# A change to a kernel

A Trainium2 kernel in raw Bass. Each change is traced through the code before it is run; then its result is given, and at the end why.

## The inputs

From the reference program:

~~~python
kernel_name = 'mk_prb_d1_jaxref_r4_6976b7'
~~~

The reference program's inputs, by name, type and shape:

~~~text
L0_attn_x: float32 [4, 2048, 256]
L0_attn_Wq: float32 [256, 1024]
L0_attn_Wk: float32 [256, 1024]
L0_attn_Wv: float32 [256, 512]
L0_attn_conv_q: float32 [1024, 4]
L0_attn_conv_k: float32 [1024, 4]
L0_attn_conv_v: float32 [512, 4]
L0_attn_Wb: float32 [256, 8]
L0_attn_Wa: float32 [256, 8]
L0_attn_A_log: float32 [8]
L0_attn_dt_bias: float32 [8]
L0_attn_Wg: float32 [256, 512]
L0_attn_norm_w: float32 [64]
L0_attn_Wo: float32 [512, 256]
L0_ffn_Wg: float32 [256, 8]
L0_ffn_W1: float32 [8, 256, 512]
L0_ffn_b1: float32 [8, 512]
L0_ffn_W2: float32 [8, 512, 256]
L0_ffn_b2: float32 [8, 256]
~~~

## The kernel

This version passes the check below. Parts that the changes do not touch are left out, as marked.

~~~python
from contextlib import ExitStack
import concourse.bass as bass
from concourse import mybir
ALU = mybir.AluOpType
ACT = mybir.ActivationFunctionType
F32 = mybir.dt.float32
BF16 = mybir.dt.bfloat16
I32 = mybir.dt.int32
AX_X = mybir.AxisListType.X
P = 128
GROUP = 4
GT = GROUP * P
D = 256
DC = D // P
# ... lines 15 to 17 left out
H = 8
DK = 128
DV = 64
TAPS = 4
QKV = 2 * H + H * DV // P
VC = H * DV // P
SMALL = E + 2 * H
NEG = -30000.0
# ... lines 26 to 28 left out
LANES = 4
CT = P // LANES
LT = GROUP * CT
NSTAT = 4 + LANES
WIDE = 128
def bc(ap, axis, n):
    ap = ap.unsqueeze(axis)
    shape = list(ap.shape)
    shape[axis] = n
    return ap.to_broadcast(shape)
def col(t, i):
    return t[:, bass.ds(i, 1)]
def build(nc, x, Wq, Wk, Wv, cq, ck, cv, Wb, Wa, A_log, dt_bias, Wg, norm_w, Wo, Wr, W1, b1, W2, b2, out):
    B, T, _ = x.shape
    N = B * T
    NT = N // P
    NG = N // GT
    MT = 2 * NT + E
    xf = x.rearrange("b t d -> (b t) d")
    of = out.rearrange("b t d -> (b t) d")
    xn_d = nc.dram_tensor("xn_rows", [N, D], F32, kind="Internal").ap()
# ... lines 50 to 52 left out
    yg_d = nc.dram_tensor("expert_out", [MT * P, D], F32, kind="Internal").ap()
    stat_d = nc.dram_tensor("token_stats", [P, NT, NSTAT, H], F32, kind="Internal").ap()
    dims = (B, T, N, NT, NG, MT)
    with ExitStack() as ctx:
        def sb(name, shape, dt=F32):
            return ctx.enter_context(nc.sbuf_tensor(name, shape, dt))
        keep = {
            "ident": sb("ident", [P, P]), "tri_q": sb("tri_q", [P, CT]), "tri_gt": sb("tri_gt", [P, P]),
# ... lines 61 to 66 left out
        attention_params = {
            "wqkv": sb("att_wqkv", [P, DC, QKV * P]), "wg": sb("att_wg", [P, DC, H * DV]), "wo": sb("att_wo", [P, VC, D]),
            "cw": sb("att_cw", [P, QKV, TAPS]), "nw": sb("att_nw", [P, 1]),
            "loaded": ctx.enter_context(nc.semaphore("att_params")),
        }
        attention_sources = (
            [(attention_params["wqkv"][:, :, a * P:b * P], w.rearrange("(c p) n -> p c n", p=P)) for a, b, w in
             ((0, H, Wk), (H, H + VC, Wv), (H + VC, QKV, Wq))]
            + [(attention_params["cw"][:, a:b, :], w.rearrange("(c p) k -> p c k", p=P)) for a, b, w in
               ((0, H, ck), (H, H + VC, cv), (H + VC, QKV, cq))]
            + [(attention_params["wg"][:, :, :], Wg.rearrange("(c p) n -> p c n", p=P)),
               (attention_params["wo"][:, :, :], Wo.rearrange("(c p) n -> p c n", p=P)),
               (attention_params["nw"][0:DV, :], norm_w.rearrange("(n a) -> n a", a=1)),
               (attention_params["nw"][DV:P, :], norm_w.rearrange("(n a) -> n a", a=1))])
        with ExitStack() as expert_ctx:
            def load(name, shape, source):
                return (expert_ctx.enter_context(nc.sbuf_tensor("moe_" + name, shape, F32)), source,
                        expert_ctx.enter_context(nc.semaphore("moe_loaded_" + name)))
            expert_params = (
                load("w1", [P, E, DC, HID], W1.rearrange("e (c p) n -> p e c n", p=P)),
                load("w2", [P, E, HC, D], W2.rearrange("e (c p) n -> p e c n", p=P)),
                load("b1r", [E * HC, P], b1.rearrange("e (c p) -> (e c) p", p=P)),
                load("b2b", [P, E, D], b2.rearrange("(o e) n -> o e n", o=1).to_broadcast([P, E, D])),
# ... lines 90 to 93 left out
def norm_and_route(nc, keep, dims, xf, Wr, Wb, Wa, A_log, dt_bias, xn_d, xnT_d, ids_d, stat_d, expert_params):
    B, T, N, NT, NG, MT = dims
    ident, tri_q, tri_gt, ones = keep["ident"], keep["tri_q"], keep["tri_gt"], keep["ones"]
    slot, wtop, tile_expert, tile_row = keep["slot"], keep["wtop"], keep["tile_expert"], keep["tile_row"]
    NI = NG // 2
    TI = 2 * GROUP
    CHOOSE, PLACE = 12, 6
    with ExitStack() as ctx:
        def sb(name, shape, dt=F32):
            return ctx.enter_context(nc.sbuf_tensor("route_" + name, shape, dt))
        def sem(name):
            return ctx.enter_context(nc.semaphore("route_" + name))
# ... lines 106 to 109 left out
        x_in = sb("x_in", [P, 2, GROUP, D])
        xn = sb("xn", [P, 2, GROUP, D])
# ... lines 112 to 145 left out
        x_v = xf.rearrange("(l g a t) d -> l g t a d", l=LANES, a=GROUP, t=CT)
        xn_v = xn_d.rearrange("(g a p) d -> g p a d", a=GROUP, p=P)
        NCONST = 15 + 2 * (LANES - 1) + LANES
        counts = {}
        @block.sync
        def _(sp):
            sp.dma_start(w_small[:, :, 0:E], Wr.rearrange("(c p) e -> p c e", p=P)).then_inc(params, 16)
            sp.dma_start(w_small[:, :, E:E + H], Wb.rearrange("(c p) e -> p c e", p=P)).then_inc(params, 16)
            sp.dma_start(w_small[:, :, E + H:SMALL], Wa.rearrange("(c p) e -> p c e", p=P)).then_inc(params, 16)
            sp.dma_start(alog[:, :], A_log.rearrange("(a h) -> a h", a=1).to_broadcast([P, H])).then_inc(params, 16)
            sp.dma_start(dtb[:, :], dt_bias.rearrange("(a h) -> a h", a=1).to_broadcast([P, H])).then_inc(params, 16)
            with sp.Fori(0, NG // 2) as i:
                for par in range(2):
                    g = 2 * i + par
                    sp.wait_ge(xn_made, 4 * g + 4)
                    for l in range(LANES):
                        sp.dma_start(x_in[CT * l:CT * l + CT, par], x_v[l, bass.ds(g, 1)].rearrange("o t a d -> (o t) a d")).then_inc(x_loaded[par], 16)
        @block.gpsimd
        def _(pool):
# ... lines 165 to 187 left out
            for l in range(LANES):
                r = slice(CT * l, CT * l + CT)
                if l + 1 < LANES:
                    pool.memset(tri_le[r, CT * l + CT:P], 0.0).then_inc(consts, 1)
                if l:
                    pool.memset(tri_gt[r, 0:CT * l], 0.0).then_inc(consts, 1)
                pool.tensor_copy(tri_q[r, :], tri_le[r, r]).then_inc(consts, 1)
# ... lines 195 to 222 left out
        def _(dve):
# ... lines 224 to 227 left out
            def normalise(i, par):
                g = 2 * i + par
                dve.wait_ge(x_loaded[par], 16 * LANES * i + 16 * LANES)
# ... lines 231 to 237 left out
                nc.vector.tensor_scalar(var_eps[:, par], mv[:, par, :, 1], LN_EPS, None, ALU.add).then_inc(ve_done, 1)
            def scale(i, par):
# ... lines 240 to 246 left out
                V.tensor_scalar(sharp[:, :], sharp[:, :], -0.5, 1.5, ALU.mult, ALU.add).then_inc(rstd_done, 1)
# ... lines 248 to 265 left out
            rw = bc(rank_w[:, :], 1, TI)
            def choose_two(i):
# ... lines 268 to 275 left out
                for hot, top, source in ((first_hot, top1, logit), (second_hot, top2, others[:, :, :])):
# ... lines 277 to 279 left out
                    link(V.tensor_tensor(marked[:, :, :], source, bc(best, 2, E), op=ALU.is_equal))
                    link(V.tensor_tensor(marked[:, :, :], marked[:, :, :], rw, op=ALU.mult))
                    link(V.tensor_reduce(pick[:, :], marked[:, :, :], op=ALU.max, axis=AX_X))
                    link(V.tensor_tensor(mine, marked[:, :, :], bc(pick[:, :], 2, E), op=ALU.is_equal))
                    if hot is first_hot:
                        link(V.scalar_tensor_tensor(out=others[:, :, :], in0=mine, scalar=-3.0e38, in1=logit, op0=ALU.mult, op1=ALU.add))
                link(V.tensor_tensor(picked[:, :, :], first_hot[:, bass.ds(TI * i, TI), :], second_hot[:, bass.ds(TI * i, TI), :], op=ALU.add))
                assert n[0] == CHOOSE
            def place_two(i):
# ... lines 289 to 294 left out
                link(V.tensor_tensor(place[:, :, :], psR[:, 0, 0:TI * E].rearrange("p (t e) -> p t e", e=E), bc(taken[:, :], 1, TI), op=ALU.add))
                link(V.tensor_tensor(taken[:, :], psR[:, 1, 0:E], taken[:, :], op=ALU.add))
# ... lines 297 to 300 left out
                for k, work in enumerate((marked, others)):
                    V.tensor_reduce(spot[:, these, k], work[:, :, :], op=ALU.add, axis=AX_X).then_inc(placed, 1)
# ... lines 303 to 337 left out
            link(V.tensor_scalar(beyond[:, :], taken[:, :], part[:, 0:1], None, ALU.add))
# ... lines 339 to 342 left out
            link(V.tensor_scalar(tot[:, :], tot[:, :], float(P - 1), None, ALU.add))
# ... lines 344 to 347 left out
            link(V.tensor_tensor_scan(out=end[:, :], data0=tiles_f[:, :], data1=zer8[:, :], initial=0.0, op0=ALU.add, op1=ALU.add))
            link(V.tensor_scalar(room[:, :], tiles_f[:, :], -float(P), float(N + P), ALU.mult, ALU.add))
            link(V.tensor_tensor(jcmp[0:1, :, :], bc(jt[0:1, :], 2, E), bc(end[0:1, :], 1, MT), op=ALU.is_ge))
            link(V.tensor_reduce(jsum[0:1, :], jcmp[0:1, :, :], op=ALU.add, axis=AX_X))
            link(V.tensor_scalar(jsum[0:1, :], jsum[0:1, :], float(E - 1), None, ALU.min))
            link(V.tensor_copy(tile_expert[0:1, :], jsum[0:1, :]))
            link(V.tensor_tensor(jrow[0:1, :, :], jcmp[0:1, :, :], bc(room[0:1, :], 1, MT), op=ALU.mult))
            link(V.tensor_reduce(jsum[0:1, :], jrow[0:1, :, 0:E - 1], op=ALU.add, axis=AX_X))
            link(V.scalar_tensor_tensor(out=jsum[0:1, :], in0=jt[0:1, :], scalar=float(P), in1=jsum[0:1, :], op0=ALU.mult, op1=ALU.add))
            link(V.tensor_scalar(jcmp[0:1, :, 0], jcmp[0:1, :, E - 1], -1.0, 1.0, ALU.mult, ALU.add))
# ... lines 358 to 361 left out
            for k, hot in enumerate((first_hot, second_hot)):
                link(V.tensor_tensor(big[k][:, :, :], hot[:, :, :], bc(base[:, :], 1, NT), op=ALU.mult))
                link(V.tensor_reduce(r1[k][:, :], big[k][:, :, :], op=ALU.add, axis=AX_X))
                link(V.tensor_tensor(r1[k][:, :], spot[:, :, k], r1[k][:, :], op=ALU.add))
                link(V.tensor_copy(slot[:, :, k], r1[k][:, :]))
            dve.wait_ge(a_step, 1)
            link(V.tensor_scalar(total[:, :], second[:, :], 1.0, None, ALU.add))
# ... lines 369 to 372 left out
            link(V.tensor_tensor(a_in[:, :, :], lg[:, :, E + H:SMALL], bc(dtb[:, :], 1, NT), op=ALU.add))
# ... lines 374 to 377 left out
            link(V.tensor_scalar(s[:, :, :], u[:, :, :], 2.0, None, ALU.add))
# ... lines 379 to 381 left out
            link(V.tensor_scalar(acc[:, :, :], s2[:, :, :], 1.0 / 17, 1.0 / 15, ALU.mult, ALU.add))
            for k in (13, 11, 9, 7, 5, 3, 1):
                link(V.tensor_tensor(acc[:, :, :], acc[:, :, :], s2[:, :, :], op=ALU.mult))
                link(V.tensor_scalar(acc[:, :, :], acc[:, :, :], 1.0 / k, None, ALU.add))
            link(V.tensor_tensor(acc[:, :, :], acc[:, :, :], s[:, :, :], op=ALU.mult))
            link(V.tensor_scalar(a_in[:, :, :], a_in[:, :, :], 0.0, None, ALU.max))
            link(V.scalar_tensor_tensor(out=acc[:, :, :], in0=acc[:, :, :], scalar=2.0, in1=a_in[:, :, :], op0=ALU.mult, op1=ALU.add))
            link(V.scalar_tensor_tensor(out=stat[:, :, 1, :], in0=acc[:, :, :], scalar=-1.0, in1=bc(expa[:, :], 1, NT), op0=ALU.mult, op1=ALU.mult))
            g_at = n[0]
            link(V.tensor_scalar(pos[:, :, :], pos[:, :, :], 1.0, None, ALU.add))
# ... lines 392 to 396 left out
        def _(act):
# ... lines 398 to 401 left out
            def store(i, par, more):
# ... lines 403 to 407 left out
                nc.scalar.activation(xnT[:, par, 0], psT[:, par, 0], ACT.Copy).then_inc(xnT_done, 1)
                if more:
# ... lines 410 to 426 left out
            for k in range(2 + LANES):
# ... lines 428 to 431 left out
            act.wait_ge(a_step, 6 + LANES)
            act.dma_start(stat_d, stat[:, :, :, :]).then_inc(stat_stored, 16)
            act.wait_ge(stat_stored, 16)
            for par in range(2):
                act.wait_ge(rows_stored[par], 8 * NG + 16)
            for par in range(2):
                act.wait_ge(cols_stored[par], 8 * NG + 16)
        @block.tensor
        def _(pe):
# ... lines 441 to 447 left out
            def columns_logits(i, par):
# ... lines 449 to 451 left out
                for c in range(DC):
                    for a in range(GROUP):
                        last = nc.tensor.transpose(psT[:, par, c, :].rearrange("p (l a t) -> p a l t", l=LANES, a=GROUP)[:, a],
# ... lines 455 to 458 left out
                for a in range(GROUP):
                    for c in range(DC):
                        for l in range(LANES):
                            last = nc.tensor.matmul(psL[CT * l:CT * l + CT, par, a * SMALL:(a + 1) * SMALL],
                                                    xnT[:, par, c, LT * l + CT * a:LT * l + CT * a + CT],
                                                    w_small[:, c, :], start=(c == 0), stop=(c == DC - 1), tile_position=(0, CT * l))
# ... lines 465 to 484 left out
            for l, dst in enumerate((psL[:, 0], psL[:, 1], psT[:, 0, 0], psT[:, 0, 1])):
                r = slice(CT * l, CT * l + CT)
                nc.tensor.matmul(dst[:, 0:NT * H], ones[r, :], stat[r, :, 1, :], start=True, stop=True, tile_position=(CT * l, 0)).then_inc(mm_step, 1)
def experts(nc, keep, dims, expert_params, xn_d, ids_d, yg_d, attention_sources, attention_loaded):
    B, T, N, NT, NG, MT = dims
    ident, tile_expert, tile_row = keep["ident"], keep["tile_expert"], keep["tile_row"]
    last_row = E * (N + P) - P
    with ExitStack() as ctx:
        def sb(name, shape, dt=F32):
            return ctx.enter_context(nc.sbuf_tensor("moe_" + name, shape, dt))
        def pair(name):
            return [ctx.enter_context(nc.psum_tensor(f"moe_{name}{i}", [P, 512], F32)) for i in range(2)]
        def sem(name):
            return ctx.enter_context(nc.semaphore("moe_" + name))
        (w1, _, w1_loaded), (w2, _, w2_loaded), (b1r, _, b1_loaded), (b2b, _, b2_loaded) = expert_params
        ids = sb("ids", [P, 2, 16], I32)
        xt = sb("xt", [P, 2, D]); xT = sb("xT", [P, 2, DC, P])
        b1T = sb("b1T", [P, E * HC])
        w1s = sb("w1s", [P, 2, DC, HID]); hT = sb("hT", [P, 2, HC, P]); y = sb("y", [P, 2, D])
# ... lines 504 to 531 left out
        def _(sp):
            def load_ids(q, par):
                sp.dma_start(ids[:, par], ids_d[tile_slots(sp, 2 * q + par), 0:16]).then_inc(ids_loaded[par], 16)
            for par in range(2):
                load_ids(0, par)
            for tile, source in attention_sources:
                sp.dma_start(tile, source).then_inc(attention_loaded, 16)
            with sp.Fori(1, MT // 2) as q:
                for par in range(2):
                    sp.wait_ge(x_loaded[par], 16 * q)
# ... lines 542 to 567 left out
        def _(act):
# ... lines 569 to 571 left out
            nc.scalar.activation(b1T[:, :], psY[1][:, 0:E * HC], ACT.Copy).then_inc(b1_kept, 1)
            act.wait_ge(b1_kept, 1)
            def step(cur, nxt, prev):
                if nxt:
# ... lines 576 to 579 left out
                    nc.scalar.activation(xT[:, par], psX[par][:, 0:D].rearrange("p (c n) -> p c n", c=DC), ACT.Copy).then_inc(xT_done, 1)
# ... lines 581 to 591 left out
        def _(dve):
# ... lines 593 to 596 left out
            def step(cur, nxt, prev):
# ... lines 598 to 603 left out
                if prev:
# ... lines 605 to 610 left out
                    nc.vector.tensor_tensor(y[:, par], psY[par][:, 0:D], b2b[:, bass.ds(e, 1), :].rearrange("p o n -> p (o n)"), op=ALU.add).then_inc(y_done, 1)
            steps(dve, step)
        @block.tensor
        def _(pe):
# ... lines 615 to 622 left out
            def step(cur, nxt, prev):
# ... lines 624 to 642 left out
                if prev:
# ... lines 644 to 648 left out
                    for c in range(HC):
                        last = nc.tensor.matmul(psY[par][:, 0:D], hT[:, par, c], w2[:, bass.ds(e, 1), c].rearrange("p o n -> p (o n)"),
# ... lines 651 to 654 left out
def attention(nc, keep, dims, loaded_params, NPARAM, xf, xnT_d, yg_d, stat_d, of):
    B, T, N, NT, NG, MT = dims
    ident, tri_q, tri_gt = keep["ident"], keep["tri_q"], keep["tri_gt"]
    U = GROUP * H
    HU = U // 2
    PAIRS = QKV // 2
    KP = H // 2
    VP = VC // 2
    INVERT = 9 + 2 * 30
    HV = H * DV
    DONE = 16 * LANES
    assert U == 32 and CT == 32 and B == LANES and T == NG * LT
    with ExitStack() as ctx:
# ... lines 668 to 679 stand in the diff
        nk = sb("nk", [P, U]); knorm = sb("knorm", [P, U])
        nq_rows = sb("nq_rows", [P, GROUP, CT]); nq = sb("nq", [P, GROUP, CT])
        qg = sb("qg", [P, 2, H, CT])
# ... lines 683 to 693 stand in the diff
        pS = ctx.enter_context(nc.psum_tensor("att_psS", [P, 2, 512], F32))
        pD, pE = pS[:, 0], pS[:, 1]
        norm_bank = pB[:, 1, 0:P]
        names = {
            "tensor": "proj_ready gate_ready norms_mm dexp_ready kk_ready qk_ready vtr_ready ktok_ready "
                      "ks_ready s_read w_ready aw_ready sup_ready otr_ready wo_ready",
            "scalar": "tap3_done tails_done silu_done sq_ready gate_done dec_done ktok_done w_spread t2_done oT_done",
            "vector": "tap taps_done norm_read nq_done nk_done kk_used qk_used vr_done elim "
                      "ks_scaled r_done o_sum s_half s_done ss_done o2_done o3_done acc1_done acc2_done fin_done",
# ... lines 703 to 711 left out
        masks = ctx.enter_context(nc.semaphore("att_masks"))
# ... lines 713 to 716 left out
        def wait(eng, name, count):
            if not isinstance(count, int) or count + CREDIT > 0:
                eng.wait_ge(s[name], count + CREDIT)
# ... lines 720 to 735 left out
        def by_lane(ap):
            return ap.rearrange("p (l t) -> p l t", l=LANES)
        def pair_by_lane(ap):
            return ap.rearrange("p h (l t) -> p h l t", l=LANES)
        def lane_rows(l):
            return slice(CT * l, CT * l + CT)
        def lane_cols(l, c):
            return slice(P * c + CT * l, P * c + CT * l + CT)
        def chunk_cols(c):
            return slice(P * c, P * c + P)
        def xt_cols(l, c):
            return slice(LT * l + CT * c, LT * l + CT * c + CT)
        def heads(ap):
            return ap.rearrange("p (h v) -> p h v", h=H)
        def token_bank(c):
            return pE if c % 2 else pD
        def gate_bank(c):
# ... lines 753 to 758 stand in the diff
            first()
            for m in range(NG - 1):
                scan(m, m % 2, m + 1)
            scan(NG - 1, 1, None)
        x_v = xf.rearrange("(l g a t) d -> l g t a d", l=LANES, a=GROUP, t=CT)
        out_v = of.rearrange("(l n t) d -> l n t d", l=LANES, t=CT)
        @block.sync
        def _(sp):
            def load_columns(m):
                wait(sp, "proj_ready", PAIRS * m)
                wait(sp, "gate_ready", GROUP * m)
                sp.dma_start(xt[:, :, :], xnT_d[:, :, bass.ds(m * GT, GT)]).then_inc(xt_loaded, 16)
            def load_stats(m, par):
                wait(sp, "ktok_done", 2 * GROUP * (m - 1))
                wait(sp, "t2_done", GROUP * (m - 1))
                wait(sp, "ks_scaled", GROUP * (m - 1))
                wait(sp, "sd_done", GROUP * (m - 1))
                sp.dma_start(mst[:, par], stat_d[:, bass.ds(m * GROUP, GROUP), :, :]).then_inc(mst_loaded, 16)
            def load_rows(m):
                wait(sp, "fin_done", GROUP * m)
                for q in out_stored:
                    sp.wait_ge(q, 2 * DONE * m + DONE)
# ... lines 781 to 787 stand in the diff
                load_columns(0)
                load_stats(0, 0)
            def scan(m, par, f):
                load_rows(m)
# ... lines 792 to 798 stand in the diff
                sp.wait_ge(q, 2 * DONE * NG + DONE)
        @block.tensor
        def _(pe):
            credits(pe, "tensor")
            pe.wait_ge(params, 16 * NPARAM)
            MM, TR = nc.tensor.matmul, nc.tensor.transpose
            def project(m, j):
# ... lines 806 to 810 left out
                elif j == KP:
# ... lines 812 to 815 left out
                    wait(pe, "oT_done", GROUP * m - 1)
                elif j == KP + 1:
                    wait(pe, "kk_used", 2 * m + 2)
                else:
                    wait(pe, "taps_done", PAIRS * m + j - 1)
                for h in range(2):
                    for c in range(DC):
                        last = MM(pair_bank(m, j)[:, h, :], wqkv[:, c, (2 * j + h) * P:(2 * j + h + 1) * P], xt[:, c, :], start=(c == 0), stop=(c == DC - 1))
                last.then_inc(s["proj_ready"], 1)
            def project_gate(m, c):
# ... lines 826 to 832 stand in the diff
                    wait(pe, "gate_done", GROUP * m + 3)
                for d in range(DC):
                    for l in range(LANES):
                        last = MM(gate_bank(c)[lane_rows(l), :], xt[:, d, xt_cols(l, c)], wg[:, d, :], start=(d == 0), stop=(d == DC - 1),
                                  tile_position=(0, CT * l))
                last.then_inc(s["gate_ready"], 1)
            def norms(m, i):
# ... lines 840 to 842 left out
                for h in (2 * i, 2 * i + 1):
                    for l in range(LANES):
                        last = MM(norm_bank[lane_rows(l), :], sel[:, CT - h:2 * CT - h], sq[:, h % 2, :].rearrange("p (c l t) -> p l c t", c=GROUP, l=LANES)[:, l],
                                  start=(h == 0), stop=(h == H - 1), tile_position=(0, CT * l))
                last.then_inc(s["norms_mm"], 1)
            def decays(m, cp):
                wait(pe, "qg_ready", 2 * m + cp + 1)
                if cp == 0:
                    wait(pe, "norm_read", m)
# ... lines 852 to 858 stand in the diff
                    for l in range(LANES):
                        kc = kT[:, par, i % H, lane_cols(l, 2 * cp + i // H)]
                        last = MM(pA[lane_rows(l), cp, CT * i:CT * i + CT], kc, kc, start=True, stop=True, tile_position=(0, CT * l))
                last.then_inc(s["kk_ready"], 1)
            def queries(m, par, cp):
                wait(pe, "silu_done", PAIRS * (m + 1))
                wait(pe, "vr_done", GROUP * (m + 1))
                for i in range(HU):
                    for l in range(LANES):
                        cols = lane_cols(l, 2 * cp + i // H)
                        last = MM(pS[lane_rows(l), cp, CT * i:CT * i + CT], kT[:, par, i % H, cols], qT[:, i % H, cols],
                                  start=True, stop=True, tile_position=(0, CT * l))
                last.then_inc(s["qk_ready"], 1)
            def values(m, c):
# ... lines 873 to 878 left out
                for j in range(VC):
                    last = TR(token_bank(c)[:, j * P:(j + 1) * P], vc[:, j, chunk_cols(c)], ident[:, :])
                last.then_inc(s["vtr_ready"], 1)
            def tokens(m, par, c, g):
                n = GROUP * m + c
                wait(pe, "ktok_done", 2 * n + g)
                for h in range(4):
                    last = TR(pB[:, 0, h * P:(h + 1) * P], kT[:, par, 4 * g + h, chunk_cols(c)], ident[:, :])
                last.then_inc(s["ktok_ready"], 1)
            def read_keys(m, par, c):
# ... lines 889 to 891 left out
                wait(pe, "s_done", n)
                wait(pe, "o_sum", n)
                for h in range(H):
                    for l in range(LANES):
                        last = MM(pC[lane_rows(l), 0, DV * h:DV * h + DV], kT[:, par, h, lane_cols(l, c)], S[:, l, DV * h:DV * h + DV],
                                  start=True, stop=True, tile_position=(0, CT * l))
                last.then_inc(s["ks_ready"], 1)
            def read_queries(m, c):
                n = GROUP * m + c
                wait(pe, "oT_done", n - 1)
                if c == 0:
                    wait(pe, "gate_done", GROUP * (m + 1))
                for h in range(H):
                    for l in range(LANES):
                        last = MM(pC[lane_rows(l), 1, DV * h:DV * h + DV], qT[:, h, lane_cols(l, c)], S[:, l, DV * h:DV * h + DV],
                                  start=True, stop=True, tile_position=(0, CT * l))
                last.then_inc(s["s_read"], 1)
            def solve(m, c):
# ... lines 910 to 913 left out
                for h in range(H):
                    for l in range(LANES):
                        r = lane_rows(l)
                        last = MM(pC[r, 0, DV * h:DV * h + DV], Y[r, c * H + h, :], R[r, DV * h:DV * h + DV],
                                  start=True, stop=True, tile_position=(CT * l, CT * l))
                last.then_inc(s["w_ready"], 1)
            def apply_state(m, c, two):
                n = GROUP * m + c
# ... lines 922 to 928 stand in the diff
                    wait(pe, "s_half", n + 1)
                for h in range(H):
                    last = MM(pS[:, h // 4, 2 * DV * (h % 4):2 * DV * (h % 4) + 2 * DV], ktok[:, c % 2, h, :], W[:, h, 2 * two:2 * two + 2, :],
                              start=True, stop=True)
                last.then_inc(s["sup_ready"], 1)
            def apply_scores(m, par, c):
                n = GROUP * m + c
                wait(pe, "w_spread", 2 * n + 2)
                apart(pe)
                for h in range(H):
                    for l in range(LANES):
                        r = lane_rows(l)
                        last = MM(pC[r, 0, DV * h:DV * h + DV], AT[r, par, c * H + h, :], W[r, h, l, :],
                                  start=True, stop=True, tile_position=(CT * l, CT * l))
                last.then_inc(s["aw_ready"], 1)
            def turn(m, c):
                n = GROUP * m + c
                wait(pe, "o3_done", n + 1)
                if c + 1 < GROUP:
                    wait(pe, "t2_done", n + 2)
                else:
                    wait(pe, "s_done", n + 1)
                for j in range(VC):
                    last = TR(turned(c)[:, j * P:(j + 1) * P], O3[:, j * P:(j + 1) * P], ident[:, :])
                last.then_inc(s["otr_ready"], 1)
# ... lines 954 to 963 stand in the diff
                keys(f, par, 1)
                if m is not None:
                    out(m, 2)
                    turn(m, 3)
                project(f, 5)
                if m is not None:
                    out(m, 3)
# ... lines 971 to 975 left out
                project(f, 7)
                tokens(f, par, 1, 0)
                values(f, 0)
                values(f, 1)
                project(f, 8)
                tokens(f, par, 1, 1)
                norms(f, 0)
# ... lines 983 to 988 stand in the diff
                norms(f, 2)
                queries(f, par, 0)
                queries(f, par, 1)
                project_gate(f, 3)
            def first():
                project(0, 0)
                project(0, 1)
                pe.wait_ge(consts, NCONST)
                pe.wait_ge(masks, 2)
                decays(0, 0)
                project(0, 2)
                decays(0, 1)
                project(0, 3)
                project(0, 4)
                after_keys(0, 0, None)
            def scan(m, par, f):
                more = f is not None
# ... lines 1006 to 1013 stand in the diff
                        if more:
                            project(f, 0)
                    solve(m, c)
                    if c:
                        read_queries(m, c)
                    if c in (1, 2):
                        tokens(m, par, c + 1, 0)
                    apply_state(m, c, 0)
                    apply_scores(m, par, c)
                    if more and c == 0:
# ... lines 1024 to 1029 left out
                    if more and c == 3:
                        decays(f, 1)
                    if more:
                        project(f, c + 1)
                if more:
# ... lines 1035 to 1041 left out
        def _(act):
# ... lines 1043 to 1046 left out
            A = nc.scalar.activation
            def tap3(m, par, j):
# ... lines 1049 to 1052 left out
                A(tails[:, 2 * j:2 * j + 2, :, :], pair_by_lane(pair_bank(m, j)[:, :, :])[:, :, :, LT - 3:LT], ACT.Copy).then_inc(s["tails_done"], 1)
                for h in range(2):
                    last = A(dst[:, h, :], pair_bank(m, j)[:, h, :], ACT.Copy, scale=cw[:, 2 * j + h, TAPS - 1:TAPS])
                last.then_inc(s["tap3_done"], 1)
            def silu(m, par, j):
# ... lines 1058 to 1065 left out
                for h in range(2):
                    last = A(conv_dst(j, par)[:, h, :].rearrange("p (c l t) -> p l c t", c=GROUP, l=LANES),
                             conv(j)[:, h, :].rearrange("p (l c t) -> p l c t", l=LANES, c=GROUP), ACT.Silu)
                last.then_inc(s["silu_done"], 1)
            def squares(m, par, j):
                wait(act, "silu_done", PAIRS * m + j + 1)
                wait(act, "norms_mm", GROUP * m + j - Q0)
                A(sq[:, :, :], conv_dst(j, par), ACT.Square).then_inc(s["sq_ready"], 1)
            def silu_gate(m, c):
                wait(act, "gate_ready", GROUP * m + c + 1)
                wait(act, "o3_done", GROUP * m)
                A(gate[:, c, :], gate_bank(c), ACT.Silu).then_inc(s["gate_done"], 1)
            def decays(m, par, cp):
                wait(act, "dexp_ready", 2 * m + cp + 1)
                wait(act, "aw_ready", GROUP * (m - 1))
                A(AT[:, par, units(cp), :], pB[:, 1, :].rearrange("p (u n) -> p u n", u=HU), ACT.Exp).then_inc(s["dec_done"], 1)
            def tokens(m, par, c, g):
# ... lines 1083 to 1087 left out
                for h in range(4 * g, 4 * g + 4):
                    last = A(ktok[:, c % 2, h, :], pB[:, 0, (h % 4) * P:(h % 4 + 1) * P], ACT.Copy, scale=mst[:, par, c, 3, h:h + 1])
                last.then_inc(s["ktok_done"], 1)
            def read(m, par, c):
# ... lines 1092 to 1094 left out
                for h in range(H):
                    last = A(t2[:, DV * h:DV * h + DV], pC[:, 1, DV * h:DV * h + DV], ACT.Copy, scale=mst[:, par, c, 2, h:h + 1])
                last.then_inc(s["t2_done"], 1)
            def spread(m, c):
                n = GROUP * m + c
                wait(act, "w_ready", n + 1)
                for two in range(2):
                    wait(act, "sup_ready", 2 * n - 1 + two)
                    if two == 0:
                        wait(act, "aw_ready", n)
                    for l in (2 * two, 2 * two + 1):
                        r = lane_rows(l)
                        last = A(W[r, :, l, :], heads(pC[r, 0, :]), ACT.Copy)
                    last.then_inc(s["w_spread"], 1)
# ... lines 1109 to 1116 stand in the diff
                    turn(m, 3)
                tap3(f, par, 5)
                silu_gate(f, 0)
                tokens(f, par, 0, 0)
                silu(f, par, 4)
                tap3(f, par, 6)
                tokens(f, par, 0, 1)
# ... lines 1124 to 1152 left out
            def scan(m, par, f):
                more = f is not None
                other = 1 - par
                for c in range(GROUP):
                    if c == 0:
                        read(m, par, 0)
                    if more:
# ... lines 1160 to 1163 left out
                    if more and c == 0:
# ... lines 1165 to 1171 left out
                    if more:
                        silu(f, other, c)
                    if more and c == 3:
                        decays(f, other, 1)
                if more:
                    after_keys(f, other, m)
                else:
                    turn(m, 3)
            sweep(act, scan, first)
        @block.vector
        def _(dve):
            credits(dve, "vector")
# ... lines 1184 to 1190 stand in the diff
                wait(dve, "tap3_done", PAIRS * m + j + 1)
                dst, src = conv(j), pair_bank(m, j)
                for d in range(1, TAPS):
                    for h in range(2):
                        if d > 1:
                            wait(dve, "tap", i + 2 * (d - 2) + h + 1)
                        late = by_lane(dst[:, h, :])[:, :, d:LT]
                        V.scalar_tensor_tensor(out=late, in0=by_lane(src[:, h, :])[:, :, 0:LT - d], scalar=cw[:, 2 * j + h, TAPS - 1 - d:TAPS - d],
                                               in1=late, op0=ALU.mult, op1=ALU.add).then_inc(s["tap"], 1)
                        yield
# ... lines 1201 to 1203 left out
                V.tensor_tensor(head, head, corr[:, 2 * j:2 * j + 2, :, :], op=ALU.add).then_inc(s["taps_done"], 1)
                yield
# ... lines 1206 to 1208 left out
            def query_norms(m):
                wait(dve, "norms_mm", GROUP * (m + 1))
                V.tensor_scalar(nq_rows[:, :, :], norm_bank.rearrange("p (c t) -> p c t", c=GROUP), L2_EPS, RMS_EPS * DK * DV,
                                ALU.add, ALU.mult).then_inc(s["norm_read"], 1)
# ... lines 1213 to 1215 left out
            def queries(m, par, cp):
# ... lines 1217 to 1219 left out
                V.tensor_tensor(at, pS[:, cp, :].rearrange("p (u n) -> p u n", u=HU), at, op=ALU.mult).then_inc(s["qk_used"], 1)
            def values(m, c):
# ... lines 1222 to 1225 left out
                V.tensor_tensor(heads(vr[:, c, :]), heads(token_bank(c)), bc(knorm[:, c * H:(c + 1) * H], 2, DV), op=ALU.mult).then_inc(s["vr_done"], 1)
            def keys(m, par, cp):
# ... lines 1228 to 1230 left out
                V.tensor_tensor(Y[:, units(cp), :], pA[:, cp, :].rearrange("p (u n) -> p u n", u=HU), AT[:, par, units(cp), :],
                                op=ALU.mult).then_inc(s["kk_used"], 1)
            def invert(m, par, others):
# ... lines 1234 to 1247 left out
                link(V.tensor_scalar(nk_lane[:, :], diagonal, L2_EPS, None, ALU.add), True)
# ... lines 1249 to 1252 left out
                link(V.scalar_tensor_tensor(out=lanes[:, :, :], in0=lanes[:, :, :], scalar=-1.0, in1=bc(eps_lane[:, :], 1, CT),
                                            op0=ALU.mult, op1=ALU.mult))
                link(V.memset(diagonal, 1.0))
                for j in range(1, 31):
# ... lines 1257 to 1259 left out
                    link(V.tensor_tensor(lanes[:, j + 1:32, 0:j], lanes[:, j + 1:32, 0:j], tmp, op=ALU.add))
                link(V.tensor_tensor(lanes[:, :, :], lanes[:, :, :], bc(eps_lane[:, :], 2, CT), op=ALU.mult))
# ... lines 1262 to 1265 left out
            def read(m, par, c):
# ... lines 1267 to 1270 left out
                V.tensor_tensor(heads(ks), heads(pC[:, 0, :]), bc(mst[:, par, c, 2, :], 2, DV), op=ALU.mult).then_inc(s["ks_scaled"], 1)
            def residual(m, c):
# ... lines 1273 to 1276 left out
                V.tensor_tensor(R[:, :], vr[:, c, :], ks, op=ALU.subtract).then_inc(s["r_done"], 1)
            def apply_state(m, c, two):
# ... lines 1279 to 1283 left out
                V.tensor_tensor(new, pS[:, :, :].rearrange("p b (h l v) -> p (b h) l v", l=2, v=DV), old,
                                op=ALU.add).then_inc(s["s_done" if two else "s_half"], 1)
            def apply_scores(m, c):
# ... lines 1287 to 1290 left out
                V.tensor_tensor(O[:, :], pC[:, 0, :], t2[:, :], op=ALU.add).then_inc(s["o_sum"], 1)
            def expert_rows(m, c):
# ... lines 1293 to 1297 left out
                V.scalar_tensor_tensor(out=xr[:, c, :], in0=yb[:, c, 0, :], scalar=wt[:, c, 0:1], in1=xr[:, c, :], op0=ALU.mult, op1=ALU.add).then_inc(s["acc1_done"], 1)
            def expert_rows_2(m, c):
                n = GROUP * m + c
                wait(dve, "acc1_done", n + 1)
                V.scalar_tensor_tensor(out=xr[:, c, :], in0=yb[:, c, 1, :], scalar=wt[:, c, 1:2], in1=xr[:, c, :], op0=ALU.mult, op1=ALU.add).then_inc(s["acc2_done"], 1)
            def squares_sum(m, c):
# ... lines 1304 to 1306 left out
                V.tensor_reduce(ss[:, :], heads(osq), op=ALU.add, axis=AX_X).then_inc(s["ss_done"], 1)
            def scale_out(m, c):
                n = GROUP * m + c
                wait(dve, "f_done", n + 1)
                V.tensor_tensor(heads(O[:, :]), heads(O[:, :]), bc(fo[:, :], 2, DV), op=ALU.mult).then_inc(s["o2_done"], 1)
                wait(dve, "o2_done", n + 1)
                wait(dve, "gate_done", n + 1)
                wait(dve, "otr_ready", n)
                V.tensor_tensor(O3[:, :], O[:, :], gate[:, c, :], op=ALU.mult).then_inc(s["o3_done"], 1)
# ... lines 1316 to 1323 stand in the diff
                    scale_out(m, 3)
                for _ in range(2):
                    next(values_first)
                keys(f, par, 0)
                keys(f, par, 1)
                def others():
                    if m is not None:
                        out(m, 2)
                        yield
                    yield from values_first
                    if m is not None:
                        out(m, 3)
                        yield
                    for j in range(5, 8):
                        yield from taps(f, par, j)
                    for c in (0, 1):
                        values(f, c)
                        yield
                    yield from taps(f, par, 8)
                    for c in (2, 3):
# ... lines 1344 to 1349 stand in the diff
                    yield
                invert(f, par, others())
            def first():
                for j in range(KP):
                    all_taps(0, 0, j)
                after_keys(0, 0, None)
            def scan(m, par, f):
                more = f is not None
                for c in range(GROUP):
# ... lines 1359 to 1366 stand in the diff
                        queries(m, par, 1)
                        query_norms(m)
                    for _ in range(2):
                        next(fill, None)
                    if c:
                        scale_out(m, c - 1)
                    for _ in range(2):
# ... lines 1374 to 1382 left out
                if more:
# ... lines 1384 to 1390 left out
        def _(pool):
            credits(pool, "gpsimd")
            G = pool
            G.memset(corr[:, 0:H, :, :], 0.0).then_inc(s["k_halo"], 1)
            G.memset(corr[:, H:QKV, :, :], 0.0).then_inc(s["vq_halo"], 1)
            for step in ("k_halo_step", "vq_halo_step"):
                G.sem_inc(s[step], 4)
            G.memset(identb[:, :], 0.0).then_inc(consts, 1)
# ... lines 1399 to 1407 left out
            G.affine_select(out=identb[:, :], in_=identb[:, :], compare_op=ALU.not_equal, fill=1.0, base=0,
# ... lines 1409 to 1411 left out
            def tap_weight(d, w):
                return bc(cw[:, :, d:d + 1], 2, LANES).to_broadcast([P, QKV, LANES, w])
            def halo(m, name, a, b, done):
# ... lines 1415 to 1417 left out
                G.tensor_tensor(corr[:, a:b, :, 0:3], tails[:, a:b, :, 0:3], tap_weight(0, 3)[:, a:b], op=ALU.mult).then_inc(step, 1)
                for d in (1, 2):
                    w = 3 - d
                    G.tensor_tensor(ctmp[:, a:b, :, 0:w], tails[:, a:b, :, d:3], tap_weight(d, w)[:, a:b], op=ALU.mult).then_inc(step, 1)
                    wait(G, now, 4 * m + 2 * d)
                    last = G.tensor_tensor(corr[:, a:b, :, 0:w], corr[:, a:b, :, 0:w], ctmp[:, a:b, :, 0:w], op=ALU.add)
# ... lines 1424 to 1429 left out
            def value_query_halo(m):
                halo(m, "vq_halo", H, QKV, PAIRS * m)
            def gather(m):
# ... lines 1433 to 1438 left out
                for c in range(GROUP):
                    for k in range(2):
                        G.indirect_dma_start(yb[:, c, k, :], None, yg_d[:, :], bass.IndirectOffsetOnAxis(ap=sidx[:, c, k:k + 1], axis=0)).then_inc(y_loaded, 16)
            def decay_sums(m, par, cp):
                G.wait_ge(mst_loaded, 16 * m + 16)
                wait(G, "dexp_ready", 2 * m + cp)
                G.tensor_tensor(qg[:, :, :, :], bc(bc(tri_q[:, :], 1, H), 1, 2), bc(mst[:, par, 2 * cp:2 * cp + 2, 1, :], 3, CT),
# ... lines 1446 to 1450 left out
            def read(m, par, c, two):
                n = GROUP * m + c
                wait(G, "s_done" if two else "s_half", n)
                G.wait_ge(mst_loaded, 16 * m + 16)
                new, old = (t[:, 2 * two:2 * two + 2, :].rearrange("p l (h v) -> p l h v", h=H) for t in (Sd, S))
                G.tensor_tensor(new, old, bc(mst[:, par, c, 4 + 2 * two:6 + 2 * two, :], 3, DV),
                                op=ALU.mult).then_inc(s["sd_done" if two else "sd_half"], 1)
            def squares(m, c):
# ... lines 1459 to 1461 left out
                G.tensor_tensor(osq, O[:, :], O[:, :], op=ALU.mult).then_inc(s["osq_done"], 1)
            def factor(m, c):
# ... lines 1464 to 1466 left out
                G.tensor_tensor(f1[:, :], ss[:, :], nq[:, c, 0:H], op=ALU.add).then_inc(s["f_step"], 1)
# ... lines 1468 to 1470 left out
            def after_keys(f, par, more):
                if more:
# ... lines 1473 to 1481 left out
            def scan(m, par, f, last):
                more = f is not None
                for c in range(GROUP):
                    if more and c == 0:
# ... lines 1486 to 1488 left out
                    elif more:
# ... lines 1490 to 1493 left out
                    elif more:
                        read(f, 1 - par, 0, 1)
                    factor(m, c)
                    if more and c == 0:
                        value_query_halo(f)
                    if more and c == 1:
                        decay_sums(f, 1 - par, 1)
                if more:
                    after_keys(f, 1 - par, not last)
            sweep(pool, lambda m, par, f: scan(m, par, f, isinstance(f, int) and f == NG - 1), first)
# ... lines 1504 to 1521 left out
~~~

## The check

Each version is built for the chip and then run in the instruction-level simulator with its race detector on. The run must end, and the outputs must be finite and agree with the reference within bounds. A version can fail by a data race, a semaphore race, a deadlock, NaN or inf, wrong values, a read of memory that it has not written, or a refusal by the build. The simulator fills memory that was never written with NaN and refuses most reads of bytes that still belong to an earlier tile. The race detector takes semaphore waits and drains, with what follows from them, as order. Queue order serves between TensorE's matmuls and transposes, except in the row-tile case below; on another engine it does not order a compute instruction's write after an earlier compute instruction's read, whatever the distance. It also counts as data races, when nothing orders them, two engines on one PSUM bank and 32-partition quadrant, reads included; two matmuls from different row tiles of one tiling mode into one bank and quadrant; and two Pool instructions in which different Q7 cores both read or both write the same 16 partitions, the cores being counted from each operand's start partition. A wait on an engine's compute instruction covers its earlier compute instructions. Most reads of SBUF or PSUM bytes last written under another tensor's name are refused, padding included.

## Change 1, to the kernel above

~~~diff
--- before.py
+++ after.py
@@ -668,12 +668,12 @@
         def sb(name, shape, dt=F32):
             return ctx.enter_context(nc.sbuf_tensor("att_" + name, shape, dt))
         wqkv, wg, wo, cw, nw, params = (loaded_params[n] for n in ("wqkv", "wg", "wo", "cw", "nw", "loaded"))
-        identb = sb("identb", [P, P], BF16); negb = sb("negb", [P, HU, CT], BF16)
+        identb = sb("identb", [P, P], BF16); negb = sb("negb", [P, CT], BF16)
         half = sb("half", [P, U]); mhalf = sb("mhalf", [P, H])
         sel = sb("sel", [P, 64])
         xt = sb("xt", [P, DC, GT])
         kT = sb("kT", [P, 2, H, GT]); qT = sb("qT", [P, H, GT]); vc = sb("vc", [P, VC, GT]); cv = sb("cv", [P, 2, 2, GT]); sq = sb("sq", [P, 2, GT])
-        tails = sb("tails", [P, QKV, LANES, 3]); corr = sb("corr", [P, QKV, LANES, 3]); ctmp = sb("ctmp", [P, QKV, LANES, 3])
+        tails = sb("tails", [P, QKV, LANES, 3]); corr = sb("corr", [P, QKV, LANES, 3]); ctmp = sb("ctmp", [P, QKV, LANES, 2])
         gate = sb("gate", [P, GROUP, HV])
         mst = sb("mst", [P, 2, GROUP, NSTAT, H]); wt = sb("wt", [P, GROUP, 2]); sidx = sb("sidx", [P, GROUP, 2], I32)
         nk_lane = sb("nk_lane", [P, CT]); rn_lane = sb("rn_lane", [P, CT]); beta_lane = sb("beta_lane", [P, CT]); eps_lane = sb("eps_lane", [P, CT])
@@ -683,11 +683,11 @@
         Y = sb("Y", [P, U, CT]); AT = sb("AT", [P, 2, U, CT])
         lanes = sb("lanes", [P, CT, CT]); lane_t = sb("lane_t", [P, 256]); vr = sb("vr", [P, GROUP, HV]); ktok = sb("ktok", [P, 2, H, P])
         S = sb("S", [P, LANES, HV]); Sd = sb("Sd", [P, LANES, HV])
-        passing = sb("passing", [P, 2, HV]); ks, osq = passing[:, 0], passing[:, 1]
+        ks = sb("ks", [P, HV])[:, :]; osq = ks
         R = sb("R", [P, HV]); W = sb("W", [P, H, LANES, DV])
         t2 = sb("t2", [P, HV]); O = sb("O", [P, HV]); O3 = sb("O3", [P, HV])
         ss = sb("ss", [P, H]); f1 = sb("f1", [P, H]); fo = sb("fo", [P, H])
-        oT = sb("oT", [P, VC, P]); yb = sb("yb", [P, GROUP, 2, D]); xr = sb("xr", [P, GROUP, D])
+        oT = sb("oT", [P, 3, VC, P]); yb = sb("yb", [P, GROUP, 2, D]); xr = sb("xr", [P, GROUP, D])
         pA = ctx.enter_context(nc.psum_tensor("att_psA", [P, 2, 512], F32))
         pB = ctx.enter_context(nc.psum_tensor("att_psB", [P, 2, 512], F32))
         pC = ctx.enter_context(nc.psum_tensor("att_psC", [P, 2, 512], F32))
@@ -753,6 +753,10 @@
             return token_bank(c) if c < 2 else pC[:, 1, :]
         def turned(c):
             return pC[:, 1, :] if c + 1 < GROUP else pD
+        def out_bank(c):
+            return pE[:, 0:D] if c >= 2 else pB[:, 0, D * c:D * c + D]
+        def outs_made(m, c):
+            return GROUP * m + (c if m == NG - 1 else (c + 2) % GROUP) + 1
         def units(cp):
             return slice(HU * cp, HU * cp + HU)
         def sweep(eng, scan, first):
@@ -781,7 +785,7 @@
                 for l in range(LANES):
                     sp.dma_start(xr[lane_rows(l), :, :], x_v[l, bass.ds(m, 1)].rearrange("o t a d -> (o t) a d")).then_inc(xr_loaded, 16)
             def store(m, c):
-                wait(sp, "fin_done", GROUP * m + c + 1)
+                wait(sp, "fin_done", outs_made(m, c))
                 for l in range(LANES):
                     sp.dma_start(out_v[l, bass.ds(GROUP * m + c, 1)].rearrange("o t d -> (o t) d"), xr[lane_rows(l), c, :]).then_inc(out_stored[c % 2], 16)
             def first():
@@ -792,7 +796,7 @@
                 if f is not None:
                     load_columns(f)
                     load_stats(f, 1 - par)
-                for c in range(GROUP):
+                for c in range(GROUP) if f is None else (2, 3, 0, 1):
                     store(m, c)
             sweep(sp, scan, first)
             for q in out_stored:
@@ -826,7 +830,7 @@
                 if c == 0:
                     wait(pe, "oT_done", GROUP * m)
                 elif c == 1:
-                    wait(pe, "fin_done", GROUP * m)
+                    wait(pe, "fin_done", GROUP * m - 2)
                 elif c == 2:
                     wait(pe, "taps_done", PAIRS * (m + 1) - 1)
                 else:
@@ -852,7 +856,7 @@
                 else:
                     wait(pe, "dec_done", 2 * m + 1)
                 MM(pB[:, 1, :], tri_gt[:, :], qg[:, :, :, :], start=True, stop=False)
-                MM(pB[:, 1, :], identb[:, :], negb[:, :, :], start=False, stop=True).then_inc(s["dexp_ready"], 1)
+                MM(pB[:, 1, :], identb[:, :], bc(negb[:, :], 1, HU), start=False, stop=True).then_inc(s["dexp_ready"], 1)
             def keys(m, par, cp):
                 wait(pe, "silu_done", PAIRS * m + KP)
                 for i in range(HU):
@@ -922,7 +926,8 @@
                 wait(pe, "w_spread", 2 * n + two + 1)
                 if two == 0:
                     wait(pe, "ktok_done", 2 * n + 2)
-                    wait(pe, "fin_done", n - 1 if c else n)
+                    if c == 0:
+                        wait(pe, "fin_done", n)
                     wait(pe, "s_done", n)
                     wait(pe, "qk_used", 2 * (m + 1))
                 else:
@@ -954,10 +959,13 @@
             def out(m, c):
                 n = GROUP * m + c
                 wait(pe, "oT_done", n + 1)
-                wait(pe, "s_done", n + (2 if c + 1 < GROUP else 1))
-                wait(pe, "fin_done", n)
+                if c >= 2:
+                    wait(pe, "s_done", GROUP * (m + 1))
+                    wait(pe, "fin_done", outs_made(m, c) - 1)
+                else:
+                    wait(pe, "ktok_done", 2 * GROUP * (m + 1) + (4 if m < NG - 1 else 0))
                 for j in range(VC):
-                    last = MM(pE[:, 0:D], oT[:, j, :], wo[:, j, :], start=(j == 0), stop=(j == VC - 1))
+                    last = MM(out_bank(c), oT[:, min(c, 2), j, :], wo[:, j, :], start=(j == 0), stop=(j == VC - 1))
                 last.then_inc(s["wo_ready"], 1)
             def after_keys(f, par, m):
                 keys(f, par, 0)
@@ -983,6 +991,9 @@
                 values(f, 2)
                 values(f, 3)
                 project(f, 9)
+                if m is not None:
+                    out(m, 0)
+                    out(m, 1)
                 norms(f, 1)
                 read_keys(f, par, 0)
                 project_gate(f, 2)
@@ -1006,8 +1017,9 @@
                 for c in range(GROUP):
                     if c:
                         read_keys(m, par, c)
-                    if c >= 2:
-                        out(m, c - 2)
+                    if not more and c == 3:
+                        out(m, 0)
+                        out(m, 1)
                     if c == 0:
                         read_queries(m, 0)
                         norms(m, 3)
@@ -1109,8 +1121,11 @@
             def turn(m, c):
                 n = GROUP * m + c
                 wait(act, "otr_ready", n + 1)
-                wait(act, "wo_ready", n)
-                A(oT[:, :, :], turned(c).rearrange("p (j n) -> p j n", j=VC), ACT.Copy).then_inc(s["oT_done"], 1)
+                if c == 3:
+                    wait(act, "wo_ready", outs_made(m, 2))
+                else:
+                    wait(act, "wo_ready", outs_made(m - 1, 3 if c == 2 else c))
+                A(oT[:, min(c, 2), :, :], turned(c).rearrange("p (j n) -> p j n", j=VC), ACT.Copy).then_inc(s["oT_done"], 1)
             def after_keys(f, par, m):
                 tap3(f, par, 4)
                 if m is not None:
@@ -1184,7 +1199,7 @@
             dve.wait_ge(params, 16 * NPARAM)
             dve.wait_ge(consts, NCONST)
             V = nc.vector
-            V.tensor_scalar(negb[:, :, :], bc(tri_q[:, :], 1, HU), -1.0, -NEG, ALU.add, ALU.mult).then_inc(masks, 1)
+            V.tensor_scalar(negb[:, :], tri_q[:, :], -1.0, -NEG, ALU.add, ALU.mult).then_inc(masks, 1)
             V.tensor_scalar(wo[:, :, :], wo[:, :, :], nw[:, 0:1], DV ** 0.5, ALU.mult, ALU.mult).then_inc(masks, 1)
             def taps(m, par, j):
                 i = TAP_OPS * (PAIRS * m + j)
@@ -1316,8 +1331,8 @@
             def out(m, c):
                 n = GROUP * m + c
                 wait(dve, "acc2_done", n + 1)
-                wait(dve, "wo_ready", n + 1)
-                V.tensor_tensor(xr[:, c, :], pE[:, 0:D], xr[:, c, :], op=ALU.add).then_inc(s["fin_done"], 1)
+                wait(dve, "wo_ready", outs_made(m, max(c, 1)))
+                V.tensor_tensor(xr[:, c, :], out_bank(c), xr[:, c, :], op=ALU.add).then_inc(s["fin_done"], 1)
             def after_keys(f, par, m):
                 values_first = taps(f, par, 4)
                 if m is not None:
@@ -1344,6 +1359,11 @@
                         values(f, c)
                         yield
                     yield from taps(f, par, 9)
+                    if m is not None:
+                        out(m, 0)
+                        yield
+                        out(m, 1)
+                        yield
                     read(f, par, 0)
                     yield
                     residual(f, 0)
@@ -1359,8 +1379,9 @@
                     if c:
                         read(m, par, c)
                         residual(m, c)
-                    if c >= 2:
-                        out(m, c - 2)
+                    if not more and c == 3:
+                        out(m, 0)
+                        out(m, 1)
                     fill = taps(f, 1 - par, c) if more else iter(())
                     if c == 0:
                         queries(m, par, 0)
~~~

### Trace

1. The diff, in order.
   - `negb` becomes `[P, CT]`; `ctmp` is narrowed from 3 to 2 columns.
   - `ks` and `osq` become one buffer.
   - `oT` now has three slots.
   - New `out_bank` puts c=0,1 in the two halves of `pB[:, 0]` and c=2,3 in `pE`. New `outs_made` gives the count of an output.
   - `store` counts and their order change.
   - `project_gate` c=1 waits for `fin_done` 4m-2.
   - The decay mask matmul reads a broadcast `negb`.
   - PE `apply_state` keeps its `fin_done` wait only at c=0.
   - PE `out` gets new waits, banks and slots. Outputs 0 and 1 move into the next `after_keys`, or to c=3 of the last scan.
   - ACT `turn` gets new `wo_ready` waits and slots.
   - DVE writes the small `negb`. Its `out` has new counts and is moved in the same way as on PE.

2. Small shapes. `ctmp[:, a:b, :, 0:w]` has w = 3-d with d in (1, 2), so w is 2 then 1 and two columns suffice in the printed uses. `negb` is written in full by `V.tensor_scalar(negb[:, :], tri_q[:, :], ...)`, with inc `masks`, and PE waits `masks` 2 in `first`. The moving operand `bc(negb[:, :], 1, HU)` is [128, 16, 32], which is 512 columns with a zero middle step and an innermost run of 32. It fits one bank and matches `pB[:, 1, :]`. It is a read, so repetition is legal, and the values are those of the earlier copies.

3. Space. `oT` adds 2 × 2048 B. `negb` frees 1024-64 = 960 B, `ctmp` 960-640 = 320 B, and the merged buffer 2048 B. Net growth is 768 B per partition. The full total includes omitted allocations and cannot be formed.

4. Does `outs_made` follow the real order? For m < NG-1, both PE and DVE do 2, 3, 0, 1. The formula gives 4m+1 and 4m+2 for c=2,3, and 4m+3 and 4m+4 for c=0,1. For m = NG-1, outputs 0 and 1 stand at c=3 and the formula gives c+1, matching 0, 1, 2, 3. `sweep` uses Python integers, so `m == NG - 1` is decided at build time. SP stores use 2, 3, 0, 1, or 0, 1, 2, 3 at the end. The counts agree.

5. `oT` slots. `turn(m, 0)` overwrites slot 0 after `outs_made(m-1, 0)` = 4m-1, when `out(m-1, 0)` has read it. `turn(m, 1)` waits 4m. `turn(m, 2)` waits for `out(m-1, 3)`, 4m-2, the last reader of slot 2. `turn(m, 3)` waits for `out(m, 2)`, which is 4m+1, or 4m+3 in the last scan. For m=0 the first three counts are -1, 0 and -2, already met once credit is allowed for. Every slot's reader is awaited, and `out` waits `oT_done` n+1 before reading.

6. Bank `pE`. `out(m, 2)` waits `s_done` 4m+4 and `fin_done` 4m; `out(m, 3)` waits 4m+1, so DVE has left the bank. `project_gate(f, 1)` then waits 4f-2 = 4m+2, exactly the read of output 3. In the next scan `apply_state` at c=0 waits `fin_done` n = 4f. At c=1..3 no output lies in `pE`, so the removed waits guarded nothing that remains. In the last scan outputs 0 and 1 use `pB`. Closed.

7. Bank `pB[:, 0]`. Its printed other user is `tokens`, read by ACT. Before `out(m, 0)` in `after_keys`, PE waits `ktok_done` 8(m+1)+4: all of group m, plus the four increments for chunks 0 and 1 of f. After the outputs, the next `tokens` is at c=1 of scan f, behind `apply_state(f, 0, 0)` with `fin_done` 4f, so DVE's reads are over. The halves share a bank: could DVE read half 0 while PE writes half 1? DVE waits `outs_made(m, max(c, 1))`, so it reads half 0 only after both. The second `start=True` clears only written-bits, as the Trainium skill's page on PSUM states; the first half's finished data stays.

8. Last scan. PE waits `ktok_done` 8·NG at c=3, before `solve(m, 3)`. Is the last `tokens` on PE already issued? No `tokens` stands in c=3 before `apply_state(m, 3, 0)`, which itself needs that count, so the second half must be in the omitted part of c=2. The place of ACT's copies for chunk 3 relative to `spread(m, 3)` is omitted; no printed line puts them behind it.

9. Does `after_keys` cycle? PE reaches `out(f-1, 0)` after `project(f, 9)`. DVE's output 0 follows `taps(f, par, 9)`, which needs that projection. ACT's `tokens(f, par, 1, 1)` needs PE work issued before. SP issues `load_columns(f)` before the stores, and `load_rows(m+1)` wants `fin_done` 4m+4, while no `expert_rows` stands in DVE's `after_keys`. No printed cycle.

10. The shared `ks`/`osq`. Pool writes `osq` of chunk c from `O`, whose `o_sum` comes after `residual(m, c)` in DVE's stream; a wait on it covers that read. In reverse, `read(m, par, c)` overwrites the bytes that `squares_sum(m, c-1)` reduced. The reduction precedes it on DVE, since `scale_out(m, c-1)` needs its result and no reduction stands between the top of loop c and that call. On DVE, queue order alone does not serve for a write after a read. PE's `read_keys` waits `s_done` n and `o_sum` n, and `ks_ready` carries them, which covers the reduction only if it precedes `s_done`. Self-waits such as `acc1_done` could also cover it.

11. The deciding lines of step 10, namely the waits of `read` and `squares_sum` and the tail of the DVE loop, are left out. For `read(f, par, 0)` the printed code closes it: `scale_out(m, 3)` has waited `f_done`, which follows the reduction. For c=1..3 the matter stays open, but no printed line shows it uncovered.

12. Weighing. Counts, slots and banks all close. The riskiest new access is the `ks` write over `osq`; the remaining risk is a race there, then a wait cycle at the last c=3. The forecast is a pass with moderate confidence.

Verdict before the run: it passes the check (chance of passing: 66 in 100).

### Result

The version passed the check. It also gave the right result on a Trainium2 chip.

## Why change 1 passed

A near version failed with a data race:

~~~text
PsumBankConflict: PSUM bank conflict (core 0): DVE READ(att_psB) and the earlier PE WRITE(att_psB) both use PSUM bank 2, partitions 0-31, and nothing orders them: the earlier instruction is PE instruction #3927 and engine DVE is only synchronized with PE instructions through #3923.
Prior Instruction I-4511 :  PE Matmult out=[dt.float32@att_psB_set+256:[[1024, 128], [1, 256]]] in=[dt.float32@att_wo_set+768:[[1024, 128], [1, 256]], dt.float32@att_oT_set+896:[[1536, 128], [1, 128]]] start_tensor_calc=False stop_tensor_calc=True tile_size=(128, 128) tile_position=(0, 0)  update:S[att_wo_ready]++1
[cut]
~~~

From that version to this one:

~~~diff
--- before.py
+++ after.py
@@ -1332,5 +1332,5 @@
                 n = GROUP * m + c
                 wait(dve, "acc2_done", n + 1)
-                wait(dve, "wo_ready", outs_made(m, c))
+                wait(dve, "wo_ready", outs_made(m, max(c, 1)))
                 V.tensor_tensor(xr[:, c, :], out_bank(c), xr[:, c, :], op=ALU.add).then_inc(s["fin_done"], 1)
             def after_keys(f, par, m):
~~~

The weakest point is `out_bank`: outputs 0 and 1 share `pB[:, 0]`, one 2 KiB bank, as two 256-column halves. PE issues `out(m, 0)` and `out(m, 1)` back to back, so DVE could read half 0 while PE writes half 1. `wait(dve, "wo_ready", outs_made(m, max(c, 1)))` prevents it: for c=0 it waits 4m+4, or 4m+2 in the last group, the count of output 1.

The near version used `outs_made(m, c)`, one less for c=0; nothing else differs. Its message names PE Matmult I-4511, writing `att_psB_set+256` from `att_oT_set+896`. A slot holds 4 × 128 = 512 elements, so 896 is slot 1, j=3: the last of output 1's four matmuls. DVE is synchronized only through #3923, four before #3927, which fits output 0's last matmul. The differing line changes only output 0's wait, so the DVE read is that of output 0.

The deciding rule stands in the check and the message: two engines on one bank and quadrant collide when nothing orders them; by the Trainium skill's PSUM page, even at disjoint columns.

Later `tokens` writes come after `apply_state(f, 0, 0)`, which waits `fin_done` 4f. For `oT`, `turn` waits each slot's last reader. The near version on a chip: not run.

The trace in hindsight. The forecast was right. Step 7 decided it: it asked whether DVE could read half 0 during PE's write of half 1 and closed that with `outs_made(m, max(c, 1))`, the very line the near version lacks.

The counts recomputed for steps 2 to 8 agree with the code.

Step 8 placed the second half of `tokens` in left-out lines, and steps 10 and 11 left the merged `ks`/`osq` buffer open because the waits of `read` and `squares_sum` are not printed. The pass settles both doubts for the simulator, without showing which left-out line does it; the chip run shows a right result only.

To carry over. When outputs of one engine are moved into halves of one PSUM bank and issued back to back, check that the reader of the first half waits for the last write into that bank, since conflicts go by bank and quadrant, not by columns.
